# Tail of the fused metaformer kernel: row normalisation shared between Pool and Vector, reordered last-batch top-k and merge work, and a new down-projection path for the second expert pass

A Trainium2 kernel in raw Bass, reviewed for correctness before it was run.

## The reference

~~~python
import numpy as np
import jax
import jax.numpy as jnp
def _softmax(x, axis=-1):
    return jax.nn.softmax(x, axis=axis)
def _gelu(x):
    return jax.nn.gelu(x, approximate=True)
def _silu(x):
    return jax.nn.silu(x)
def _sigmoid(x):
    return jax.nn.sigmoid(x)
def _layernorm(x, axis=-1, eps=1e-05):
    m = jnp.mean(x, axis=axis, keepdims=True)
    v = jnp.var(x, axis=axis, keepdims=True)
    return (x - m) / jnp.sqrt(v + eps)
def _scatter_add(tgt, idx, src, axis=0):
    return tgt.at[idx].add(src)
def _segment_sum(src, seg, n):
    return jax.ops.segment_sum(src, seg, n)
kernel_name = 'mk_metaformer_d1_conv_nchw128_r2_27ddea'
def setup_inputs(seed: int=0):
    np.random.seed(seed)
    _w = jnp.asarray
    def _rec_inputs():
        import jax
        import jax.numpy as jnp
        _gk = jax.random.key(seed)
        x = -7.109e-05 + 0.9999 * jax.random.normal(jax.random.fold_in(_gk, 1), (8, 64, 128, 128), jnp.float32)
        return x
    x = _rec_inputs()
    def _L0_conv_setup():
        import jax, jax.numpy as jnp
        import numpy as np
        C = 64
        GROUPS = 8
        EPS = 1e-05
        key = jax.random.key(seed)
        ks = jax.random.split(key, 7)
        x = jax.random.normal(ks[0], (8, C, 128, 128), dtype=jnp.float32)
        gn_w = jax.random.normal(ks[1], (C,), dtype=jnp.float32) * 0.02 + 1.0
        gn_b = jax.random.normal(ks[2], (C,), dtype=jnp.float32) * 0.02
        w1 = jax.random.normal(ks[3], (C, C), dtype=jnp.float32) * (1.0 / np.sqrt(C))
        b1 = jax.random.normal(ks[4], (C,), dtype=jnp.float32) * 0.02
        w2 = jax.random.normal(ks[5], (C, C), dtype=jnp.float32) * (1.0 / np.sqrt(C))
        b2 = jax.random.normal(ks[6], (C,), dtype=jnp.float32) * 0.02
        return {'x': x, 'gn_w': gn_w, 'gn_b': gn_b, 'w1': w1, 'b1': b1, 'w2': w2, 'b2': b2}
    _L0_conv_all = _L0_conv_setup()
    _L0_conv_in = {k: v for k, v in _L0_conv_all.items() if k in ('gn_w', 'gn_b', 'w1', 'b1', 'w2', 'b2')}
    del _L0_conv_all
    def _L0_ffn_setup():
        import jax, jax.numpy as jnp
        import numpy as np
        B, S, D, E, H, O, K = (256, 1024, 64, 32, 256, 64, 8)
        key = jax.random.key(seed)
        k0, k1, k2, k3 = jax.random.split(key, 4)
        x = jax.random.normal(k0, (B, S, D), dtype=jnp.float32)
        gate_w = jax.random.normal(k1, (E, D), dtype=jnp.float32) * (1.0 / np.sqrt(D))
        gate_b = jnp.zeros((E,), dtype=jnp.float32)
        weight1 = jax.random.uniform(k2, (E, D + 1, H), dtype=jnp.float32, minval=-1.0, maxval=1.0) * (1.0 / np.sqrt(D + 1))
        weight2 = jax.random.uniform(k3, (E, H + 1, O), dtype=jnp.float32, minval=-1.0, maxval=1.0) * (1.0 / np.sqrt(H + 1))
        return {'x': x, 'gate_w': gate_w, 'gate_b': gate_b, 'weight1': weight1, 'weight2': weight2}
    _L0_ffn_all = _L0_ffn_setup()
    _L0_ffn_in = {k: v for k, v in _L0_ffn_all.items() if k in ('gate_w', 'gate_b', 'weight1', 'weight2')}
    del _L0_ffn_all
    return {'x': x, 'L0_conv_gn_w': _L0_conv_in['gn_w'], 'L0_conv_gn_b': _L0_conv_in['gn_b'], 'L0_conv_w1': _L0_conv_in['w1'], 'L0_conv_b1': _L0_conv_in['b1'], 'L0_conv_w2': _L0_conv_in['w2'], 'L0_conv_b2': _L0_conv_in['b2'], 'L0_ffn_gate_w': _L0_ffn_in['gate_w'], 'L0_ffn_gate_b': _L0_ffn_in['gate_b'], 'L0_ffn_weight1': _L0_ffn_in['weight1'], 'L0_ffn_weight2': _L0_ffn_in['weight2']}
def reference(x, L0_conv_gn_w, L0_conv_gn_b, L0_conv_w1, L0_conv_b1, L0_conv_w2, L0_conv_b2, L0_ffn_gate_w, L0_ffn_gate_b, L0_ffn_weight1, L0_ffn_weight2):
    import jax
    import jax.numpy as jnp
    def _L0_conv_ref(x, gn_w, gn_b, w1, b1, w2, b2):
        import jax, jax.numpy as jnp
        import numpy as np
        C = 64
        GROUPS = 8
        EPS = 1e-05
        x_ifft = jnp.fft.ifft2(jnp.fft.fft2(x, axes=(-2, -1)), axes=(-2, -1)).real.astype(x.dtype)
        B, Ch, H, W = x_ifft.shape
        g = x_ifft.reshape(B, GROUPS, Ch // GROUPS, H, W)
        mean = g.mean(axis=(2, 3, 4), keepdims=True)
        var = g.var(axis=(2, 3, 4), keepdims=True)
        xn = ((g - mean) * jax.lax.rsqrt(var + EPS)).reshape(B, Ch, H, W)
        xn = xn * gn_w[None, :, None, None] + gn_b[None, :, None, None]
        h = jnp.einsum('oc,bchw->bohw', w1, xn) + b1[None, :, None, None]
        h = jax.nn.relu(h)
        ffn = jnp.einsum('oc,bchw->bohw', w2, h) + b2[None, :, None, None]
        return x_ifft + ffn
    def _L0_ffn_ref(x, gate_w, gate_b, weight1, weight2):
        import jax, jax.numpy as jnp
        import numpy as np
        B, S, D, E, H, O, K = (256, 1024, 64, 32, 256, 64, 8)
        Bn, Sn, Dn = x.shape
        logits = jnp.einsum('bsd,ed->bse', x, gate_w) + gate_b
        probs = jax.nn.softmax(logits, axis=1)
        vals, idx = jax.lax.top_k(probs.transpose(0, 2, 1), K)
        topv = vals.transpose(0, 2, 1)
        topi = idx.transpose(0, 2, 1)
        flat_idx = topi.reshape(Bn, K * E)
        gathered = jnp.take_along_axis(x, flat_idx[:, :, None], axis=1)
        gathered = gathered.reshape(Bn, K, E, Dn)
        pooled = jnp.einsum('bked,bke->bed', gathered, topv)
        ones = jnp.ones((E, Bn, 1), dtype=x.dtype)
        h = jnp.concatenate([pooled.transpose(1, 0, 2), ones], axis=-1)
        h = jax.nn.gelu(jnp.einsum('ebd,edh->ebh', h, weight1), approximate=False)
        h = jnp.concatenate([h, ones], axis=-1)
        out = jnp.einsum('ebh,eho->ebo', h, weight2)
        out = out.transpose(1, 0, 2)
        weighted = jnp.einsum('beo,bke->bkeo', out, topv).reshape(Bn, K * E, O)
        outputs = jnp.zeros((Bn, Sn, O), dtype=x.dtype)
        outputs = outputs.at[jnp.arange(Bn)[:, None], flat_idx].add(weighted)
        return outputs
    def _gn(v, G=32, eps=1e-05):
        B_, C_, H_, W_ = v.shape
        g = v.reshape(B_, G, C_ // G, H_, W_)
        m = jnp.mean(g, axis=(2, 3, 4), keepdims=True)
        s = jnp.var(g, axis=(2, 3, 4), keepdims=True)
        return ((g - m) / jnp.sqrt(s + eps)).reshape(v.shape)
    def _ln_c(v, eps=1e-06):
        m = jnp.mean(v, axis=1, keepdims=True)
        s = jnp.var(v, axis=1, keepdims=True)
        return (v - m) / jnp.sqrt(s + eps)
    def _ln_t(v, eps=1e-05):
        m = jnp.mean(v, axis=-1, keepdims=True)
        s = jnp.var(v, axis=-1, keepdims=True)
        return (v - m) / jnp.sqrt(s + eps)
    def _to_tokens(v):
        B_, C_, H_, W_ = v.shape
        return v.reshape(B_, C_, H_ * W_).transpose(0, 2, 1)
    def _from_tokens(t, like):
        B_, C_, H_, W_ = like.shape
        return t.transpose(0, 2, 1).reshape(B_, C_, H_, W_)
    x = x + _L0_conv_ref(_ln_c(x), L0_conv_gn_w, L0_conv_gn_b, L0_conv_w1, L0_conv_b1, L0_conv_w2, L0_conv_b2)
    t = _to_tokens(x)
    t = t + _L0_ffn_ref(_ln_t(t), L0_ffn_gate_w, L0_ffn_gate_b, L0_ffn_weight1, L0_ffn_weight2)
    x = _from_tokens(t, x)
    return x
_drawn_inputs = setup_inputs
def setup_inputs(seed=0):
    import zlib
    import numpy as np
    out = dict(_drawn_inputs(seed))
    spreads = {'L0_ffn_gate_b': (0.0, 0.8)}
    factors = {'L0_conv_gn_w': 7.238,
     'L0_conv_gn_b': 8.0,
     'L0_conv_b1': 21.524,
     'L0_conv_b2': 5.331,
     'L0_ffn_gate_w': 8.0,
     'L0_ffn_weight1': 8.0,
     'L0_ffn_weight2': 8.0}
    for name, (base, spread) in spreads.items():
        noise = np.random.default_rng([zlib.crc32(name.encode()), seed]).standard_normal(out[name].shape)
        drawn = base * np.exp(spread * noise) if base else spread * noise
        out[name] = jnp.asarray(drawn.astype(out[name].dtype))
    for name, factor in factors.items():
        out[name] = (out[name] * factor).astype(out[name].dtype)
    return out
~~~

## The kernel before

This version passed the check below.

Parts that the change does not touch are left out, as marked.

~~~python
from contextlib import ExitStack
import concourse.bass as bass
from concourse import mybir
F32 = mybir.dt.float32
F32R = mybir.dt.float32r
U32 = mybir.dt.uint32
ALU = mybir.AluOpType
ACT = mybir.ActivationFunctionType
AX = mybir.AxisListType
P = 128
C = 64
HALVES = 2
NB = 8
PIX = 128 * 128
HW = PIX // HALVES
CH = 512
SUB = 256
UN = 2 * CH
NU = HW // UN
NG = NU // 2
NE = 32
K = 8
HID = 256
EPS_C = 1e-6
EPS = 1e-5
GN_GROUP = 8
GATHERS = K * NE // P
PASSES = ((0, 6), (6, 8))
ADDS = ((0, 2), (2, 4), (4, 6), (6, 7), (7, 8))
SCATTERS = tuple((b, g) for b0 in (0, 2, 4) for g in range(2) for b in range(b0, b0 + 2)) + ((6, 0), (7, 0), (6, 1), (7, 1))
PIECES = 4
PIECE = HW // 2 // PIECES
RING = 6
CAND = PIECES * K
MRG = 2 * CAND + PIECES
SQC = 3
C_JOBS = {(0, 0): 0, (0, 1): 1, (0, 2): 2, (1, 0): 3, (2, 0): 4, (2, 1): 5, (2, 2): 6, (3, 0): 7}
S_JOBS = {(4, 0): 0, (4, 1): 1, (4, 2): 2, (5, 0): 3, (5, 1): 4, (5, 2): 5, (6, 0): 6, (6, 1): 7}
L_JOBS = {(1, 1): 0, (1, 2): 1, (3, 1): 2, (3, 2): 3}
E_JOBS = {(7, 0): 0, (7, 2): 1}
M_JOB, LAST_M_JOB = (7, 0), (7, 1)
L_UNITS = (0, 1, 4, 5)
VALUES_AT = {1: 0, 2: 1, 3: 2, 4: 3}
PLACES_AT = {2: 0, 3: 1, 4: 2, 5: 3}
EXPLOG_AT = {3: 0, 4: 1, 5: 2, 6: 3}
LATE_ADDS = (6, 7)
DIAGS_AT, PAIR_AT = (1, 2, 3), (2, 4, 5)
# ... lines 48 to 72 left out
def mk_metaformer_kernel(nc, x, gn_w, gn_b, w1T, b1, w2T, b2, gateT, gate_b, e_w1, e_w2, e_b2, *outs):
    ctx = ExitStack()
    with ctx:
        def sb(name, shape, dt=F32):
            return ctx.enter_context(nc.sbuf_tensor(name, shape, dt))
        def banks(name, n=1):
            return ctx.enter_context(nc.psum_tensor(name, [P, n * CH], F32))
        def sem(name):
            return ctx.enter_context(nc.semaphore(name))
# ... lines 82 to 120 left out
        fold = sb("fold", [P, 4, NE])
        pixbase = sb("pixbase", [P, CAND])
        cval = sb("cval", [P, 4 * CAND])
        top_i = sb("top_i", [P, CAND], U32)
        top_hi = sb("top_hi", [P, CAND], U32)
        nmax = sb("nmax", [P, PIECES])
        best = sb("best", [P, 2 * K])
        fval, fposf = best[:, 0:K], best[:, K:2 * K]
        fpos = sb("fpos", [P, K], U32)
        mine = sb("mine", [P, 2 * GATHERS, 4])
        pick = sb("pick", [P, 2 * GATHERS])
        onehot = junk[:, 0:2 * GATHERS * 4 * CAND].bitcast(F32).rearrange("p (f r k) -> p f r k", f=GATHERS, r=4)
        gbm = sb("gbm", [P, 4])
        tval = sb("tval", [P, GATHERS])
        dexp = sb("dexp", [P, 4, PIECES])
        djunk = sb("djunk", [P, 4, PIECES])
        pxf = sb("pxf", [P, GATHERS])
        idx_all = sb("idx_all", [P, NB, GATHERS], U32)
        px_all = sb("px_all", [P, NB, GATHERS])
# ... lines 140 to 149 left out
        eq = xs[0][:, HW // 2:HW].rearrange("p (b f i) -> p b f i", b=NB, f=GATHERS)
        late = lg[:, 2 * PIECE:4 * PIECE]
        pool_f = late[0:C + 1, 0:NE * NB + 3 * NB]
        diags = [eq[:, 7 - p % 2].rearrange("p f i -> p (f i)") for p in range(3)] + [late[:, 2 * CH:3 * CH]]
        hg = us[1][:, 0:4 * CH]
        ht = us[1][:, 4 * CH:5 * CH]
        eot = us[1][:, 5 * CH:7 * CH]
        zc = us[1][:, 7 * CH:9 * CH].rearrange("p (b g c) -> p b g c", b=NB, g=GATHERS)
        id2 = gcen
        eb2t = w1n[0][:, 0:NE]
        bc, cv = banks("bc", 2), banks("cv", 2)
        tl, st1, st2 = banks("tl", 2), banks("st1"), banks("st2")
        lgp, pt = tl[:, 0:CH], tl[:, CH:2 * CH]
        first_banks = [bc, cv]
        bc_of = [bc[:, 0:CH], bc[:, CH:2 * CH]]
        pc, pd = cv[:, 0:CH], cv[:, CH:2 * CH]
        gn_p = bc[:, 0:2]
        gnb_p = bc[:, 2:3]
        mrg_p = bc[:, CH:CH + 4 * MRG]
# ... lines 169 to 183 left out
        ln2_steps, rstd2_ready = sem("ln2_steps"), sem("rstd2_ready")
        top_steps, top_ready, expl_done, cnd4_ready = (sem(n) for n in ("top_steps", "top_ready", "expl_done", "cnd4_ready"))
        mrg_steps, bias_ready, tval_done, idx_ready = (sem(n) for n in ("mrg_steps", "bias_ready", "tval_done", "idx_ready"))
        idx_out = sem("idx_out")
        rows_in = [sem(f"rows_in{i}") for i in range(NB // 2)]
        scattered = [sem(f"scattered{i}") for i in range(len(outs))]
        zero_ready, ht_ready = sem("zero_ready"), sem("ht_ready")
        t2_done = sem("t2_done")
        ln_steps, rvar_ready, rln_done, ry_ready = (sem(n) for n in ("ln_steps", "rvar_ready", "rln_done", "ry_ready"))
        rsum_done, rmean_ready, rsq_done, rscale_ready = (sem(n) for n in ("rsum_done", "rmean_ready", "rsq_done", "rscale_ready"))
        z_ready, pool_done, pooled_ready = (sem(n) for n in ("z_ready", "pool_done", "pooled_ready"))
        ew_in, l1_done, gelu_done, l2_done = (sem(n) for n in ("ew_in", "l1_done", "gelu_done", "l2_done"))
        eo_ready, ob_done, diag_ready = (sem(n) for n in ("eo_ready", "ob_done", "diag_ready"))
        pxr_done, eq_ready, z_done, add_done, row_ready = (
            sem(n) for n in ("pxr_done", "eq_ready", "z_done", "add_done", "row_ready"))
        pex_done, ebias_ready = sem("pex_done"), sem("ebias_ready")
        pool_steps, const_steps = sem("pool_steps"), sem("const_steps")
        x_h = x.rearrange("b c (h m n) -> b h c m n", h=HALVES, m=NG)
        out_ts = [o.rearrange("(h u p t) c -> u p h (t c)", h=HALVES, u=NU, p=P) for o in outs]
# ... lines 203 to 218 left out
        class Steps:
            def __init__(self, eng, s, base):
                self.eng, self.sem, self.base, self.n = eng, s, base, 0
            def __call__(self, ins):
                self.n += 1
                ins.then_inc(self.sem, 1)
                self.eng.wait_ge(self.sem, self.base + self.n)
        def newton(link, v, y, a, eps):
# ... lines 227 to 230 left out
        def _(sp):
# ... lines 232 to 239 left out
            for g in range(4):
                sp.dma_start(gate_bias[NE * g:NE * g + NE, :], gate_b.rearrange("(e a) -> e a", a=1)).then_inc(w_in, 16)
            sp.wait_ge(const_d, 1)
            for h in range(HALVES):
                r = slice(C * h, C * h + C)
                sp.dma_start(w1bd[r, r], w1T).then_inc(w_in, 16)
                sp.dma_start(w2bd[r, r], w2T).then_inc(w_in, 16)
                sp.dma_start(gbd[r, NE * h:NE * h + NE], gateT).then_inc(w_in, 16)
            for m in range(NG):
                sp.wait_ge(sumx_done, m + 1)
                load(1, m, 1)
            def load_weights(part):
                e = slice(NE // 8 * part, NE // 8 * (part + 1))
                if part == 0:
                    sp.wait_ge(grp_done, 7 * NG)
                    sp.dma_start(eb2, e_b2).then_inc(ew_in, 16)
                sp.dma_start(ew1[:, e], e_w1[:, e]).then_inc(ew_in, 16)
                sp.dma_start(ew2[:, e], e_w2[:, e]).then_inc(ew_in, 16)
            def store(b, u):
                sp.wait_ge(tok_done, NU * b + u + 1)
# ... lines 260 to 278 left out
        def _(pe):
# ... lines 280 to 441 left out
            def prologue():
# ... lines 443 to 448 left out
                pe.wait_ge(w_in, 16 * 18)
                pe.matmul(lgp[:, 0:C], cen[:], gbd[:], start=True, stop=True).then_inc(const_t, 1)
                xc_square_sums(0, NG - 1)
                for k in range(NU):
# ... lines 453 to 456 left out
                norm_bias(0)
            def pool_rows(b0, b1):
                for b in range(b0, b1):
                    for g in range(GATHERS):
                        mm = pe.matmul(pc[0:C, NE * b:NE * b + NE], zs[:, b, g, :], esel[:],
                                       start=(g == 0), stop=(g == GATHERS - 1))
                mm.then_inc(pool_done, 1)
            def spread_pixels(p):
                pe.wait_ge(diag_ready, p + 1)
                pe.wait_ge(bc_used, job_count(7, "L", 1) if p == 0 else job_count(7, "L", 3) if p < 3 else job_count(8, "M", 7))
                wait(pe, eq_ready, p - 1)
                pe.matmul(bc_of[p % 2], ones[:], diags[p], start=True, stop=True).then_inc(pxr_done, 1)
            pe.wait_ge(const_v, 1)
            prologue()
# ... lines 471 to 474 left out
            def experts_in(p):
                pe.wait_ge(z_ready, p + 1)
                if p == 0:
                    pe.wait_ge(x1_done, NU * NB)
                pool_rows(*PASSES[p])
            def experts_up(p):
# ... lines 481 to 484 left out
                for e in range(NE):
# ... lines 486 to 488 left out
                    if e % 8 == 7:
                        mm.then_inc(l1_done, 1)
                    if p == 1 and e == 7:
                        pe.wait_ge(z_done, 1)
            def experts_turn(p):
                for i in range(4):
                    pe.wait_ge(gelu_done, 4 * p + i + 1)
                    for k in range(4):
                        mm = pe.transpose(h_banks[i][:, P * k:P * k + P], hg[:, CH * i + P * k:CH * i + P * k + P], ident[:])
                    mm.then_inc(t2_done, 1)
            def experts_down(p):
                pe.wait_ge(ht_ready, 4 * p + 4)
                for e in range(0, NE, 2):
                    for k in range(2):
                        for par in range(2):
                            col = 32 * (2 * (e // 4) + k) + NB * ((e + par) % 4)
                            mm = pe.matmul(pd[C * par:C * par + C, NB * (e // 2):NB * (e // 2) + NB], ew2[:, e + par, k, :],
                                           ht[:, col:col + NB], start=(k == 0), stop=(k == 1), skip_group_check=True)
                mm.then_inc(l2_done, 1)
            def expert_rows(p):
                b0, b1 = PASSES[p]
                pe.wait_ge(eo_ready, p + 1)
                for b in range(b0, b1):
                    mm = pe.matmul(pt[:, C * (b - b0):C * (b - b0) + C], eot[:, P * b:P * b + P], id2[:], start=True, stop=True)
                mm.then_inc(ob_done, 1)
            def add_rows(i):
                part = ADDS[i][0] // PASSES[1][0]
                pe.wait_ge(z_done, part + 1)
                pe.wait_ge(eq_ready, 3 + part)
# ... lines 518 to 521 left out
                for b in range(*ADDS[i]):
                    for g in range(GATHERS):
                        col = GATHERS * C * (b - ADDS[i][0]) + C * g
                        for f in range(GATHERS):
                            mm = pe.matmul(add_banks[i % 2][:, col:col + C], eq[:, b, f, P * g:P * g + P], zc[:, b, f, :],
                                           start=(f == 0), stop=(f == GATHERS - 1))
                mm.then_inc(add_done, 1)
            x1_sums(NB - 1, 1, NG - 1)
            x1_square_sums(NB - 1, NG - 1)
            tokens(NB - 1, 1, NU - 1)
            logits(NB - 1, 1, NU - 1)
            pe.wait_ge(ew_in, 16 * 17)
            for h in range(HALVES):
                mm = pe.matmul(pd[C * h:C * h + C, 0:NE], eb2, ident[0:NE, 0:NE], start=True, stop=True)
            mm.then_inc(pex_done, 1)
            spread_stat(NB, "E", 2)
            experts_in(0)
            spread_stat(NB, "E", 3)
            experts_up(0)
            experts_turn(0)
            spread_stat(NB, "M", NB - 1)
            experts_down(0)
            expert_rows(0)
            spread_pixels(3)
            experts_in(1)
            experts_up(1)
            add_rows(0)
            experts_turn(1)
            add_rows(1)
            experts_down(1)
            add_rows(2)
            expert_rows(1)
            for i in (3, 4):
                add_rows(i)
        @block.scalar
        def _(act):
            def rsqrt_start(v, ln, y, eps, ln_done, y_ready, count):
                nc.scalar.activation(ln, v, ACT.Ln, bias=eps).then_inc(ln_done, 1)
                act.wait_ge(ln_done, count)
                nc.scalar.activation(y, ln, ACT.Exp, scale=-0.5).then_inc(y_ready, 1)
            def token_rsqrt(part, b0, b1):
                act.wait_ge(rvar_ready, part + 1)
                n = slice(GATHERS * b0, GATHERS * b1)
                rsqrt_start(tr[:, 1, n], tr[:, 3, n], tr[:, 2, n], 0.0, rln_done, ry_ready, part + 1)
            def row_sums(p):
                act.wait_ge(rows_in[p], 16 * GATHERS * 2)
                for b in (2 * p, 2 * p + 1):
                    for g in range(GATHERS):
                        ins = nc.scalar.activation(zs[:, b, g, :], rows_all[:, b, g, :], ACT.Copy,
                                                   accum_out=tr[:, 0, GATHERS * b + g:GATHERS * b + g + 1])
                ins.then_inc(rsum_done, 1)
            def row_square_sums(p):
                act.wait_ge(rmean_ready, 1 if p < 2 else 2)
                for b in (2 * p, 2 * p + 1):
                    for g in range(GATHERS):
                        n = GATHERS * b + g
                        ins = nc.scalar.activation(zs[:, b, g, :], rows_all[:, b, g, :], ACT.Square, bias=tr[:, 0, n:n + 1],
                                                   accum_out=tr[:, 1, n:n + 1])
                ins.then_inc(rsq_done, 1)
            def scaled_rows():
                act.wait_ge(rscale_ready, 1)
                for b in range(*PASSES[0]):
                    for g in range(GATHERS):
                        n = GATHERS * b + g
                        ins = nc.scalar.activation(zs[:, b, g, :], rows_all[:, b, g, :], ACT.Identity, bias=tr[:, 3, n:n + 1],
                                                   scale=tr[:, 5, n:n + 1])
                ins.then_inc(z_ready, 1)
            def relu(b, par, u):
                act.wait_ge(c_done, NU * b + u + 1)
                wait(act, d_done, NU * b + u)
                if u == 0:
                    act.wait_ge(w1n_ready, 2 * (b + 1))
                nc.scalar.activation(hid[:], cv[:], ACT.Relu, bias=b1n[:, par:par + 1]).then_inc(h_done, 1)
            def token_copy(b, u):
                act.wait_ge(t_done, NU * b + u + 1)
                wait(act, stored[u % 2], 16 * ((NU * b + u) // 2))
                nc.scalar.activation(tok[u % 2][:].rearrange("p h t c -> p t h c"),
                                     tl[:].rearrange("p (t h c) -> p t h c", t=8, h=2), ACT.Copy).then_inc(tok_done, 1)
            def logits_copy(b, u):
                act.wait_ge(e_done, NU * b + u + 1)
                i = PIECES * b + u // 2
                if i >= RING:
                    act.wait_ge(expl_done, i - RING + 1)
                col = place(b, u // 2) + CH * (u % 2)
                nc.scalar.activation(lg[:, col:col + CH], lgp, ACT.Copy).then_inc(lcopy_done, 1)
            def square_x1(b, par, u):
                act.wait_ge(x1_done, NU * b + u + 1)
                wait(act, grp_done, NG * b + u // 2)
                nc.scalar.activation(unit(sqx, u, 2), unit(xs[par], u), ACT.Square).then_inc(sqx_done, 1)
            def square_at(it, at):
                if at in jobs_of(it):
                    square_stat(it, *jobs_of(it)[at])
            def square_stat(it, kind, k):
                n = it + 1
                if kind == "C":
                    used(act, it, kind, k)
                    wait(act, sumsq_done, NG * n + (k - 1) // 2 if k >= SQC else NG * n)
                    nc.scalar.activation(unit(sqc, k, SQC), unit(us[n % 2], k), ACT.Square).then_inc(sqc_done, 1)
                if kind == "S":
                    used(act, it, kind, k)
                    wait(act, usq_done, NU * n + k)
                    if k == 0:
                        wait(act, gnred_ready, 2 * n)
                        wait(act, idx_ready, it - 1)
                    nc.scalar.activation(junk[:], unit(us[n % 2], k), ACT.Square, accum_out=gsq[:, k:k + 1]).then_inc(usq_done, 1)
            def explog(t, i):
                act.wait_ge(top_ready, PIECES * t + i + 1)
                nc.scalar.activation(piece(t, i), piece(t, i), ACT.Exp, bias=nmax[:, i:i + 1],
                                     accum_out=cnd[:, 2 * CAND + i:2 * CAND + i + 1]).then_inc(expl_done, 1)
            def ln2_mean_square(f):
                act.wait_ge(grp_done, NG * (f + 1) if f < NB - 1 else NG * (NB - 1) + 2 * (f - NB + 2))
                nc.scalar.activation(ta[:], st2[:, 0:SUB], ACT.Square).then_inc(msq_done, 1)
            def ln2_rsqrt(t):
                act.wait_ge(var2_ready, t + 1)
                rsqrt_start(v2[:], ta[:], y2[:], 0.0, ln2_done, y2_ready, t + 1)
            def merge_exps(m):
                act.wait_ge(bias_ready, m + 1)
                nc.scalar.activation(tval[:], pick[:, 0:GATHERS], ACT.Exp, bias=gbm[:, 1:2]).then_inc(tval_done, 1)
                nc.scalar.activation(dexp[:], cval[:, 0:4 * CAND:K].rearrange("p (r i) -> p r i", r=4), ACT.Exp,
                                     bias=gbm[:, 1:2]).then_inc(tval_done, 1)
            def ln1_rsqrt(n):
                act.wait_ge(sumsq_done, NG * (n + 1))
                if n == 0:
                    act.wait_ge(const_v, 2)
                nc.scalar.activation(lnv[:], st1[:, SUB:2 * SUB], ACT.Ln, bias=gt[:, 10:11]).then_inc(lnv_done, 1)
                act.wait_ge(lnv_done, n + 1)
                nc.scalar.activation(y0[:], lnv[:], ACT.Exp, scale=-0.5).then_inc(y0_ready, 1)
            def norm_rsqrt(n):
                act.wait_ge(gnv_ready, n + 1)
                rsqrt_start(gt[:, 3:4], gt[:, 8:9], gt[:, 4:5], 0.0, gnln_done, gny_ready, n + 1)
            def step(it, s):
# ... lines 653 to 698 left out
                for s in range(NU):
                    step(it, s)
            row_square_sums(1)
            ln2_mean_square(NB)
            row_square_sums(2)
            ln2_rsqrt(NB)
            token_copy(NB - 1, NU - 1)
            token_rsqrt(0, 0, 6)
            logits_copy(NB - 1, NU - 1)
            explog(7, 0)
            scaled_rows()
            merge_exps(NB - 2)
            explog(7, 1)
            def gelu(p):
                nc.scalar.preload_act_table_set("gelu_and_others")
                for i in range(4):
                    act.wait_ge(l1_done, 4 * p + i + 1)
                    nc.scalar.activation(hg[:, CH * i:CH * i + CH], h_banks[i], ACT.Gelu).then_inc(gelu_done, 1)
            gelu(0)
            nc.scalar.preload_act_table_set("natural_log_exp_and_others")
            for i in (2, 3):
                explog(7, i)
            merge_exps(7)
            token_rsqrt(1, 6, NB)
            gelu(1)
        @block.vector
        def _(dve):
            def use_at(it, at):
                if at in jobs_of(it):
                    use_spread(it, *jobs_of(it)[at])
            def use_spread(it, kind, k):
                n, t = it + 1, it - 1
# ... lines 731 to 746 left out
                else:
                    ins = nc.vector.tensor_tensor_reduce(unit(us[n % 2], k), unit(us[n % 2], k), stat[:], 1.0, 0.0,
                                                         ALU.mult, ALU.add, gsum[:, k:k + 1])
                ins.then_inc(bc_used, 1)
            def x1(b, par, u):
                dve.wait_ge(d_done, NU * b + u + 1)
                dve.wait_ge(s_done, NU * b + u + 1)
                xu = unit(xs[par], u)
# ... lines 755 to 773 left out
            def norm_reduce(n):
                used(dve, n - 1, "S", NU - 1)
                nc.vector.tensor_reduce(gs[:, 0:1], gsum[:], AX.X, ALU.add).then_inc(gnred_ready, 1)
                dve.wait_ge(usq_done, NU * (n + 1))
                nc.vector.tensor_reduce(gs[:, 1:2], gsq[:], AX.X, ALU.add).then_inc(gnred_ready, 1)
            gns = Steps(dve, gn_steps, 0)
            def norm_variance(n):
# ... lines 781 to 803 left out
            def ln2_variance(f):
# ... lines 805 to 807 left out
                link(nc.vector.scalar_tensor_tensor(out=var, in0=st2[:, SUB:2 * SUB], scalar=EPS, in1=ta[:],
                                                    op0=ALU.add, op1=ALU.subtract))
                nc.vector.tensor_scalar(v2[:], var, EPS, None, ALU.max).then_inc(var2_ready, 1)
            def ln2_rstd(f):
                link = ln2
# ... lines 813 to 818 left out
                assert link.n == LN2_STEPS * (f + 1), link.n
            def top_values(t, i):
                link = Steps(dve, top_steps, TOP_STEPS * t + 2 * i)
                for k in range(2 * (i // 2), 2 * (i // 2) + 2):
                    dve.wait_ge(bc_used, scaled(t, k))
                link(nc.vector.max(cnd[:, K * i:K * i + K], piece(t, i)))
            def top_places(t, i):
                link = Steps(dve, top_steps, TOP_STEPS * t + 2 * i + 1)
                link(nc.vector.max_index(top_i[:, K * i:K * i + K], cnd[:, K * i:K * i + K], piece(t, i)))
                nc.vector.tensor_scalar(nmax[:, i:i + 1], cnd[:, K * i:K * i + 1], -1.0, None, ALU.mult).then_inc(top_ready, 1)
            def candidates(t):
# ... lines 830 to 837 left out
                nc.vector.tensor_tensor(cnd4[:], cnd[:].unsqueeze(1).broadcast_to([P, 4, MRG]),
                                        kmask[:].unsqueeze(2).broadcast_to([P, 4, MRG]), ALU.mult).then_inc(cnd4_ready, 1)
            def merge_pixels(it, m):
                link = Steps(dve, mrg_steps, MRG_STEPS * m)
# ... lines 842 to 858 left out
                return link
            def merge_values(m, link):
                dve.wait_ge(tval_done, 2 * (m + 1))
                link(nc.vector.tensor_tensor(djunk[:], dexp[:], mrg[:, :, CAND:], ALU.mult))
# ... lines 863 to 917 left out
            def row_means(i):
                dve.wait_ge(rsum_done, 2 + i)
                n = slice(0, 4 * GATHERS) if i == 0 else slice(4 * GATHERS, 6 * GATHERS)
                nc.vector.tensor_scalar(tr[:, 0, n], tr[:, 0, n], -1.0 / C, None, ALU.mult).then_inc(rmean_ready, 1)
            def row_variances():
                dve.wait_ge(rsq_done, 3)
                var = tr[:, 1, 0:6 * GATHERS]
                nc.vector.tensor_scalar(var, var, 1.0 / C, EPS, ALU.mult, ALU.add).then_inc(rvar_ready, 1)
            def row_scales():
                less, var, y, a, rs, ws = (tr[:, i, 0:6 * GATHERS] for i in range(6))
                dve.wait_ge(ry_ready, 1)
                newton(lns, var, y, a, 0.0)
                lns(nc.vector.scalar_tensor_tensor(out=rs, in0=a, scalar=1.5, in1=y, op0=ALU.add, op1=ALU.mult))
                lns(nc.vector.tensor_tensor(ws, rs, tv_all[:, 0:6].rearrange("p b g -> p (b g)"), ALU.mult))
                nc.vector.tensor_tensor(a, less, ws, ALU.mult).then_inc(rscale_ready, 1)
            def token_norm():
                b0, b1 = PASSES[1]
                n0, n1 = GATHERS * b0, GATHERS * b1
                shape = [P, n1 - n0, C]
                r = rows_all.rearrange("p b g c -> p (b g) c")[:, n0:n1]
                zz = zs.rearrange("p b g c -> p (b g) c")[:, n0:n1]
                q = late[:, CH:CH + (n1 - n0) * C].rearrange("p (n c) -> p n c", c=C)
                mean, var, y, a, rs, ws = (tr[:, i, n0:n1] for i in range(6))
                dve.wait_ge(rows_in[3], 16 * GATHERS * (b1 - b0))
                lns(nc.vector.tensor_reduce(mean, r, AX.X, ALU.add))
                lns(nc.vector.tensor_scalar(mean, mean, 1.0 / C, None, ALU.mult))
                lns(nc.vector.tensor_tensor(zz, r, mean.unsqueeze(2).broadcast_to(shape), ALU.subtract))
                lns(nc.vector.tensor_tensor(q, zz, zz, ALU.mult))
                lns(nc.vector.tensor_reduce(var, q, AX.X, ALU.add))
                nc.vector.tensor_scalar(var, var, 1.0 / C, EPS, ALU.mult, ALU.add).then_inc(rvar_ready, 1)
                dve.wait_ge(ry_ready, 2)
                newton(lns, var, y, a, 0.0)
                lns(nc.vector.scalar_tensor_tensor(out=rs, in0=a, scalar=1.5, in1=y, op0=ALU.add, op1=ALU.mult))
                lns(nc.vector.tensor_tensor(ws, rs, tv_all[:, b0:b1].rearrange("p b g -> p (b g)"), ALU.mult))
                nc.vector.tensor_tensor(zz, zz, ws.unsqueeze(2).broadcast_to(shape), ALU.mult).then_inc(z_ready, 1)
            def diagonals(p):
                dve.wait_ge(idx_ready, 2 * p + 2)
                pairs = px_all[:, 2 * p:2 * p + 2, :].rearrange("p b g -> p (b g)")
                shape = [P, 2 * GATHERS, P]
                nc.vector.tensor_tensor(diags[p].rearrange("p (n i) -> p n i", i=P), ident[:].unsqueeze(1).broadcast_to(shape),
                                        pairs.unsqueeze(2).broadcast_to(shape), ALU.mult).then_inc(diag_ready, 1)
            def equal_pixels(p):
                dve.wait_ge(pxr_done, p + 1)
                for i, b in enumerate((2 * p, 2 * p + 1)):
                    for f in range(GATHERS):
                        ins = nc.vector.tensor_scalar(eq[:, b, f, :], bc_of[p % 2][:, SUB * i:SUB * i + SUB],
                                                      px_all[:, b, f:f + 1], None, ALU.is_equal)
                ins.then_inc(eq_ready, 1)
                dve.wait_ge(eq_ready, p + 1)
            cs = Steps(dve, const_steps, 0)
# ... lines 968 to 975 left out
            for h in range(HALVES):
                for d in range(2):
                    ins = nc.vector.memset(sw[C * h:C * h + C, h + 16 * d:h + 16 * d + 34 * 7 + 1:34], 1.0 / C)
            ins.then_inc(const_v, 1)
            dve.wait_ge(const_p, 1)
            for q in range(4):
# ... lines 982 to 995 left out
            cs(ins)
            nc.vector.tensor_tensor(cen[:], ident[:], cen[:], ALU.subtract).then_inc(const_v, 1)
            dve.wait_ge(const_v, 2)
            for k in range(NU):
# ... lines 1000 to 1015 left out
            def pooled(p):
# ... lines 1017 to 1020 left out
                else:
                    dve.wait_ge(l1_done, 4)
                nc.vector.tensor_copy(pool_f[0:C, 0:NE * NB].rearrange("c (e b) -> c b e", b=NB)[:, b0:b1],
                                      pc[0:C, 0:NE * NB].rearrange("c (b e) -> c b e", b=NB)[:, b0:b1]).then_inc(pooled_ready, 1)
            def turned(p):
                for i in range(4):
                    dve.wait_ge(t2_done, 4 * p + i + 1)
                    nc.vector.tensor_copy(ht[:, P * i:P * i + P].rearrange("p (a b) -> p a b", b=NB),
                                          h_banks[i].rearrange("p (a r) -> p a r", r=32)[:, :, 0:NB]).then_inc(ht_ready, 1)
            def expert_outs(p):
                b0, b1 = PASSES[p]
                dve.wait_ge(l2_done, p + 1)
                for par in range(2):
                    rows, shape = slice(C * par, C * par + C), [C, b1 - b0, 4, NE // 2]
                    e2 = pd[rows, 0:NE // 2 * NB].rearrange("o (e b) -> o b e", b=NB)[:, b0:b1]
                    for k in range(4):
                        ins = nc.vector.tensor_tensor(
                            eot[rows].rearrange("o (b k e) -> o b k e", b=NB, k=4)[:, b0:b1, k, par:NE:2],
                            eb2t[rows, par:NE:2].unsqueeze(1).broadcast_to([C, b1 - b0, NE // 2]), e2, ALU.add)
                ins.then_inc(eo_ready, 1)
            def contributions(p):
                b0, b1 = PASSES[p]
                dve.wait_ge(ob_done, p + 1)
                shape = [P, b1 - b0, GATHERS, C]
                nc.vector.tensor_tensor(zc[:, b0:b1],
                                        pt[:, 0:C * (b1 - b0)].rearrange("p (b c) -> p b c", c=C).unsqueeze(2).broadcast_to(shape),
                                        tv_all[:, b0:b1].unsqueeze(3).broadcast_to(shape), ALU.mult).then_inc(z_done, 1)
            def result_rows(i):
                b0, b1 = ADDS[i]
                dve.wait_ge(add_done, i + 1)
                rv = rows_all[:, b0:b1].rearrange("p b g c -> p (b g c)")
                nc.vector.tensor_tensor(rv, rv, add_banks[i % 2][:, 0:GATHERS * C * (b1 - b0)], ALU.add).then_inc(row_ready, 1)
            top_values(7, 0)
            ln2_variance(NB)
            top_places(7, 0)
            row_variances()
            ln2_rstd(NB)
            row_scales()
            use_spread(NB, "E", 2)
            top_values(7, 1)
            use_spread(NB, "E", 3)
            pooled(0)
            dve.wait_ge(pex_done, 1)
            nc.vector.tensor_copy(eb2t, pd[:, 0:NE]).then_inc(ebias_ready, 1)
            link = merge_pixels(NB - 1, NB - 2)
            top_places(7, 1)
            merge_values(NB - 2, link)
            for i in (2, 3):
                top_values(7, i)
                top_places(7, i)
            candidates(7)
            turned(0)
            use_spread(NB, "M", NB - 1)
            link = merge_pixels(NB, NB - 1)
            merge_values(NB - 1, link)
            diagonals(3)
            lns(nc.vector.tensor_tensor(id2[:], ident[:, 0:C], ident[:, C:P], ALU.add))
            expert_outs(0)
            token_norm()
            contributions(0)
            pooled(1)
            equal_pixels(3)
            result_rows(0)
            turned(1)
            result_rows(1)
            expert_outs(1)
            result_rows(2)
            contributions(1)
            for i in (3, 4):
                result_rows(i)
        @block.gpsimd
        def _(pool):
            cp = Steps(pool, pool_steps, 0)
            cp(nc.gpsimd.memset(ident[:], 0.0))
            nc.gpsimd.affine_select(out=ident[:], in_=ident[:], compare_op=ALU.not_equal, fill=1.0, base=0,
# ... lines 1096 to 1098 left out
            for h in range(HALVES):
# ... lines 1100 to 1104 left out
                ins = nc.gpsimd.affine_select(out=v, in_=v, compare_op=ALU.is_ge, fill=0.0, base=GN_GROUP - 1, pattern=pat,
                                              channel_multiplier=-1)
            ins.then_inc(const_p, 1)
            def gather(b):
                for q in range(2):
                    pool.wait_ge(stored[q], 16 * (NU // 2) * (b + 1))
                pool.wait_ge(idx_out, b + 1)
                for g in range(GATHERS):
                    nc.gpsimd.indirect_dma_start(
                        rows_all[:, b, g, :], None, outs[b],
                        bass.IndirectOffsetOnAxis(ap=idx_all[:, b, g:g + 1], axis=0)).then_inc(rows_in[b // 2], 16)
            def add(n, k):
                used(pool, n - 1, "S", k)
                if n == 0 and k == 0:
                    pool.wait_ge(w1n_ready, 2)
                if k in LATE_ADDS:
                    pool.wait_ge(x1_done, NU * n + 2)
                xu, su = unit(xs[n % 2], k), unit(us[n % 2], k)
                nc.gpsimd.tensor_tensor(xu, xu, su, ALU.add).then_inc(s_done, 1)
            pool.wait_ge(const_p, 2)
            for n in range(NB):
                for k in range(NU):
                    add(n, k)
            for b in range(6):
                pool.wait_ge((x1_done, h_done)[b % 2], NU * (NB - 1) + 2 + (b + 1) // 2 + b % 2)
                gather(b)
            pool.wait_ge(expl_done, PIECES * (NB - 1))
            pool.wait_ge(h_done, NU * NB)
            pool.wait_ge(d_done, NU * NB)
            nc.gpsimd.memset(pool_f, 1.0)
            nc.gpsimd.memset(eot, 0.0).then_inc(zero_ready, 1)
            gather(6)
            gather(7)
            before = [0] * len(outs)
            for b, g in SCATTERS:
                pool.wait_ge(row_ready, 1 + [b0 <= b < b1 for b0, b1 in ADDS].index(True))
                wait(pool, scattered[b], 16 * before[b])
                nc.gpsimd.indirect_dma_start(
                    outs[b], bass.IndirectOffsetOnAxis(ap=idx_all[:, b, g:g + 1], axis=0),
                    rows_all[:, b, g, :], None).then_inc(scattered[b], 16)
                before[b] += 1
            for q in range(len(outs)):
                pool.wait_ge(scattered[q], 16 * before[q])
def kernel(x, L0_conv_gn_w, L0_conv_gn_b, L0_conv_w1, L0_conv_b1, L0_conv_w2, L0_conv_b2,
           L0_ffn_gate_w, L0_ffn_gate_b, L0_ffn_weight1, L0_ffn_weight2):
# ... lines 1150 to 1164 left out
    for name, a in ins.items():
        a = np.ascontiguousarray(a)
        arrays[f"in_{name}"] = a
        args.append(nc.dram_tensor(f"in_{name}", a.shape, mybir.dt.from_np(a.dtype), kind="ExternalInput").ap())
    names = [f"out_rows{b}" for b in range(NB)]
    for name in names:
        args.append(nc.dram_tensor(name, (PIX, C), F32, kind="ExternalOutput").ap())
# ... lines 1172 to 1176 left out
~~~

## The change

The change shortens the serial tail after the last batch. Pool now centres the gathered rows of batches 0 to 5 and Vector scales them, which takes that work off Scalar; the square sums write their unused output to `hid`. The last top-k pieces and the merges are reordered so that the first expert pass starts earlier.
For the second pass, batches 6 and 7, the down projection becomes eight wide matmuls with the turned hidden values stationary and eight experts' weights moving. A mask and a reduction then pick each row's own expert, and a selection matmul plus a bias matmul spread the results to the (k, e) rows.

~~~diff
--- before.py
+++ after.py
@@ -126,8 +126,9 @@
         nmax = sb("nmax", [P, PIECES])
         best = sb("best", [P, 2 * K])
         fval, fposf = best[:, 0:K], best[:, K:2 * K]
         fpos = sb("fpos", [P, K], U32)
+        mask8 = sb("mask8", [P, 8])
         mine = sb("mine", [P, 2 * GATHERS, 4])
         pick = sb("pick", [P, 2 * GATHERS])
         onehot = junk[:, 0:2 * GATHERS * 4 * CAND].bitcast(F32).rearrange("p (f r k) -> p f r k", f=GATHERS, r=4)
         gbm = sb("gbm", [P, 4])
@@ -155,8 +156,11 @@
         ht = us[1][:, 4 * CH:5 * CH]
         eot = us[1][:, 5 * CH:7 * CH]
         zc = us[1][:, 7 * CH:9 * CH].rearrange("p (b g c) -> p b g c", b=NB, g=GATHERS)
         id2 = gcen
+        sel = late[:, 3 * CH:3 * CH + 2 * P].rearrange("p (b k e) -> p b k e", b=2, k=4)
+        outs8 = us[1][:, 0:CH].rearrange("p (e c) -> p e c", e=8)
+        outs1 = us[1][:, CH:CH + C]
         eb2t = w1n[0][:, 0:NE]
         bc, cv = banks("bc", 2), banks("cv", 2)
         tl, st1, st2 = banks("tl", 2), banks("st1"), banks("st2")
         lgp, pt = tl[:, 0:CH], tl[:, CH:2 * CH]
@@ -189,9 +193,10 @@
         scattered = [sem(f"scattered{i}") for i in range(len(outs))]
         zero_ready, ht_ready = sem("zero_ready"), sem("ht_ready")
         t2_done = sem("t2_done")
         ln_steps, rvar_ready, rln_done, ry_ready = (sem(n) for n in ("ln_steps", "rvar_ready", "rln_done", "ry_ready"))
-        rsum_done, rmean_ready, rsq_done, rscale_ready = (sem(n) for n in ("rsum_done", "rmean_ready", "rsq_done", "rscale_ready"))
+        rsum_done, rmean_ready, rsq_done, rcent_done = (sem(n) for n in ("rsum_done", "rmean_ready", "rsq_done", "rcent_done"))
+        sel_ready, mask_ready = sem("sel_ready"), sem("mask_ready")
         z_ready, pool_done, pooled_ready = (sem(n) for n in ("z_ready", "pool_done", "pooled_ready"))
         ew_in, l1_done, gelu_done, l2_done = (sem(n) for n in ("ew_in", "l1_done", "gelu_done", "l2_done"))
         eo_ready, ob_done, diag_ready = (sem(n) for n in ("eo_ready", "ob_done", "diag_ready"))
         pxr_done, eq_ready, z_done, add_done, row_ready = (
@@ -504,8 +509,24 @@
                             col = 32 * (2 * (e // 4) + k) + NB * ((e + par) % 4)
                             mm = pe.matmul(pd[C * par:C * par + C, NB * (e // 2):NB * (e // 2) + NB], ew2[:, e + par, k, :],
                                            ht[:, col:col + NB], start=(k == 0), stop=(k == 1), skip_group_check=True)
                 mm.then_inc(l2_done, 1)
+            def last_experts_down():
+                pe.wait_ge(ht_ready, 8)
+                for k in range(2):
+                    for i in range(4):
+                        mm = pe.matmul(pd[32 * i:32 * i + 32, :], ht[:, 64 * i + k:64 * i + 64:2], ew2[:, 8 * i:8 * i + 8, k, :],
+                                       start=(k == 0), stop=(k == 1), skip_group_check=True)
+                mm.then_inc(l2_done, 1)
+            def last_expert_rows():
+                b0, b1 = PASSES[1]
+                pe.wait_ge(sel_ready, 1)
+                pe.wait_ge(eo_ready, 2)
+                for b in range(b0, b1):
+                    out = pt[:, C * (b - b0):C * (b - b0) + C]
+                    pe.matmul(out, fold[0:NE, :, :].rearrange("p g e -> p (g e)"), eb2, start=True, stop=False)
+                    mm = pe.matmul(out, sel[:, b - b0].rearrange("p k e -> p (k e)"), outs1, start=False, stop=True)
+                mm.then_inc(ob_done, 1)
             def expert_rows(p):
                 b0, b1 = PASSES[p]
                 pe.wait_ge(eo_ready, p + 1)
                 for b in range(b0, b1):
@@ -533,25 +554,25 @@
             pe.wait_ge(ew_in, 16 * 17)
             for h in range(HALVES):
                 mm = pe.matmul(pd[C * h:C * h + C, 0:NE], eb2, ident[0:NE, 0:NE], start=True, stop=True)
             mm.then_inc(pex_done, 1)
-            spread_stat(NB, "E", 2)
+            for k in (2, 3):
+                spread_stat(NB, "E", k)
             experts_in(0)
-            spread_stat(NB, "E", 3)
             experts_up(0)
             experts_turn(0)
             spread_stat(NB, "M", NB - 1)
             experts_down(0)
+            spread_pixels(3)
             expert_rows(0)
-            spread_pixels(3)
             experts_in(1)
             experts_up(1)
             add_rows(0)
             experts_turn(1)
             add_rows(1)
-            experts_down(1)
+            last_experts_down()
             add_rows(2)
-            expert_rows(1)
+            last_expert_rows()
             for i in (3, 4):
                 add_rows(i)
         @block.scalar
         def _(act):
@@ -571,22 +592,15 @@
                                                    accum_out=tr[:, 0, GATHERS * b + g:GATHERS * b + g + 1])
                 ins.then_inc(rsum_done, 1)
             def row_square_sums(p):
                 act.wait_ge(rmean_ready, 1 if p < 2 else 2)
+                act.wait_ge(d_done, NU * NB)
                 for b in (2 * p, 2 * p + 1):
                     for g in range(GATHERS):
                         n = GATHERS * b + g
-                        ins = nc.scalar.activation(zs[:, b, g, :], rows_all[:, b, g, :], ACT.Square, bias=tr[:, 0, n:n + 1],
+                        ins = nc.scalar.activation(hid[:, C * n:C * n + C], rows_all[:, b, g, :], ACT.Square, bias=tr[:, 0, n:n + 1],
                                                    accum_out=tr[:, 1, n:n + 1])
                 ins.then_inc(rsq_done, 1)
-            def scaled_rows():
-                act.wait_ge(rscale_ready, 1)
-                for b in range(*PASSES[0]):
-                    for g in range(GATHERS):
-                        n = GATHERS * b + g
-                        ins = nc.scalar.activation(zs[:, b, g, :], rows_all[:, b, g, :], ACT.Identity, bias=tr[:, 3, n:n + 1],
-                                                   scale=tr[:, 5, n:n + 1])
-                ins.then_inc(z_ready, 1)
             def relu(b, par, u):
                 act.wait_ge(c_done, NU * b + u + 1)
                 wait(act, d_done, NU * b + u)
                 if u == 0:
@@ -704,12 +718,10 @@
             ln2_rsqrt(NB)
             token_copy(NB - 1, NU - 1)
             token_rsqrt(0, 0, 6)
             logits_copy(NB - 1, NU - 1)
-            explog(7, 0)
-            scaled_rows()
-            merge_exps(NB - 2)
-            explog(7, 1)
+            for i in (0, 1):
+                explog(7, i)
             def gelu(p):
                 nc.scalar.preload_act_table_set("gelu_and_others")
                 for i in range(4):
                     act.wait_ge(l1_done, 4 * p + i + 1)
@@ -717,8 +729,9 @@
             gelu(0)
             nc.scalar.preload_act_table_set("natural_log_exp_and_others")
             for i in (2, 3):
                 explog(7, i)
+            merge_exps(NB - 2)
             merge_exps(7)
             token_rsqrt(1, 6, NB)
             gelu(1)
         @block.vector
@@ -923,14 +936,18 @@
                 dve.wait_ge(rsq_done, 3)
                 var = tr[:, 1, 0:6 * GATHERS]
                 nc.vector.tensor_scalar(var, var, 1.0 / C, EPS, ALU.mult, ALU.add).then_inc(rvar_ready, 1)
             def row_scales():
-                less, var, y, a, rs, ws = (tr[:, i, 0:6 * GATHERS] for i in range(6))
+                var, y, a, rs, ws = (tr[:, i, 0:6 * GATHERS] for i in range(1, 6))
                 dve.wait_ge(ry_ready, 1)
                 newton(lns, var, y, a, 0.0)
                 lns(nc.vector.scalar_tensor_tensor(out=rs, in0=a, scalar=1.5, in1=y, op0=ALU.add, op1=ALU.mult))
                 lns(nc.vector.tensor_tensor(ws, rs, tv_all[:, 0:6].rearrange("p b g -> p (b g)"), ALU.mult))
-                nc.vector.tensor_tensor(a, less, ws, ALU.mult).then_inc(rscale_ready, 1)
+            def scaled_rows():
+                ws = tr[:, 5, 0:6 * GATHERS]
+                zz = zs.rearrange("p b g c -> p (b g) c")[:, 0:6 * GATHERS]
+                dve.wait_ge(rcent_done, 1)
+                nc.vector.tensor_tensor(zz, zz, ws.unsqueeze(2).broadcast_to([P, 6 * GATHERS, C]), ALU.mult).then_inc(z_ready, 1)
             def token_norm():
                 b0, b1 = PASSES[1]
                 n0, n1 = GATHERS * b0, GATHERS * b1
                 shape = [P, n1 - n0, C]
@@ -1026,8 +1043,18 @@
                 for i in range(4):
                     dve.wait_ge(t2_done, 4 * p + i + 1)
                     nc.vector.tensor_copy(ht[:, P * i:P * i + P].rearrange("p (a b) -> p a b", b=NB),
                                           h_banks[i].rearrange("p (a r) -> p a r", r=32)[:, :, 0:NB]).then_inc(ht_ready, 1)
+            def last_turned():
+                for i in range(4):
+                    dve.wait_ge(t2_done, 4 + i + 1)
+                    nc.vector.tensor_copy(ht[:, 64 * i:64 * i + 64].rearrange("p (s b k) -> p k s b", s=4, b=4)[:, :, :, 2:4],
+                                          h_banks[i].rearrange("p (k s r) -> p k s r", k=4, s=4)[:, :, :, 6:8]).then_inc(ht_ready, 1)
+            def last_expert_outs():
+                dve.wait_ge(l2_done, 2)
+                lns(nc.vector.tensor_tensor(outs8, pd.rearrange("p (e c) -> p e c", e=8),
+                                            mask8[:].unsqueeze(2).broadcast_to([P, 8, C]), ALU.mult))
+                nc.vector.tensor_reduce(outs1, outs8.rearrange("p e c -> p c e"), AX.X, ALU.add).then_inc(eo_ready, 1)
             def expert_outs(p):
                 b0, b1 = PASSES[p]
                 dve.wait_ge(l2_done, p + 1)
                 for par in range(2):
@@ -1056,35 +1083,40 @@
             row_variances()
             ln2_rstd(NB)
             row_scales()
             use_spread(NB, "E", 2)
+            scaled_rows()
             top_values(7, 1)
             use_spread(NB, "E", 3)
+            top_places(7, 1)
+            top_values(7, 2)
+            top_places(7, 2)
             pooled(0)
             dve.wait_ge(pex_done, 1)
             nc.vector.tensor_copy(eb2t, pd[:, 0:NE]).then_inc(ebias_ready, 1)
+            top_values(7, 3)
+            top_places(7, 3)
             link = merge_pixels(NB - 1, NB - 2)
-            top_places(7, 1)
-            merge_values(NB - 2, link)
-            for i in (2, 3):
-                top_values(7, i)
-                top_places(7, i)
             candidates(7)
             turned(0)
+            merge_values(NB - 2, link)
             use_spread(NB, "M", NB - 1)
             link = merge_pixels(NB, NB - 1)
             merge_values(NB - 1, link)
             diagonals(3)
             lns(nc.vector.tensor_tensor(id2[:], ident[:, 0:C], ident[:, C:P], ALU.add))
+            nc.vector.tensor_reduce(mask8[:].rearrange("p (q s) -> p q s", q=2),
+                                    ident[:].rearrange("p (i s b q) -> p q s i b", i=4, s=4, b=4), AX.XY, ALU.add).then_inc(mask_ready, 1)
+            dve.wait_ge(mask_ready, 1)
             expert_outs(0)
             token_norm()
             contributions(0)
             pooled(1)
             equal_pixels(3)
             result_rows(0)
-            turned(1)
+            last_turned()
             result_rows(1)
-            expert_outs(1)
+            last_expert_outs()
             result_rows(2)
             contributions(1)
             for i in (3, 4):
                 result_rows(i)
@@ -1132,8 +1164,18 @@
             pool.wait_ge(h_done, NU * NB)
             pool.wait_ge(d_done, NU * NB)
             nc.gpsimd.memset(pool_f, 1.0)
             nc.gpsimd.memset(eot, 0.0).then_inc(zero_ready, 1)
+            pool.wait_ge(rmean_ready, 2)
+            zz, rr = (t.rearrange("p b g c -> p (b g) c")[:, 0:6 * GATHERS] for t in (zs, rows_all))
+            less = tr[:, 0, 0:6 * GATHERS].unsqueeze(2).broadcast_to([P, 6 * GATHERS, C])
+            nc.gpsimd.tensor_tensor(zz, rr, less, ALU.add).then_inc(rcent_done, 1)
+            for b in range(2):
+                for q in range(2):
+                    own = ident[:].rearrange("p (i s b q) -> p b q i s", i=4, s=4, b=4)[:, 2 + b, q]
+                    ins = nc.gpsimd.tensor_copy(sel[:, b].rearrange("p k (i q s) -> p k q i s", i=4, q=2)[:, :, q],
+                                                own.unsqueeze(1).broadcast_to([P, 4, 4, 4]))
+            ins.then_inc(sel_ready, 1)
             gather(6)
             gather(7)
             before = [0] * len(outs)
             for b, g in SCATTERS:
~~~

## The check

The check is the build for the chip, then a run in the instruction-level simulator with its race detector on. The run must end, and the outputs must be finite and agree with the reference within bounds. The ways it can end:

A. it passes
B. a data race: two accesses to the same memory (SBUF, PSUM or DRAM) that nothing orders, a PSUM bank conflict among them
C. a semaphore race: a wait that different increments can meet, or an increment or clear that is not ordered with a wait and can change what the wait sees
D. deadlock or hang: instructions wait on each other for ever, whether the build finds the cycle, the simulator stops, or the run times out
E. NaN or inf turns up in an output or on the way
F. wrong values: finite, but they differ from the reference by more than the check allows
G. a read of memory that was never written or still holds another tile's data, or an access out of bounds
H. the build refuses the kernel: no space, an operand or instruction that the hardware rules do not allow, or a check of the builder such as low-precision accumulation
I. the chip stops the program with an error

## The review, before the run

**New expert path, indices.** `last_turned` writes `ht` column 64i + 16s + 4b + k4, with b in 2:4, from bank column 128·k4 + 32s + r, r = 6:8. These are batches 6 and 7, and k4 = 2·half + k as in `experts_down`. The stationary slice `ht[:, 64 * i + k:64 * i + 64:2]` has 32 columns j = 8s + 2b + half. Output row 32i + j therefore needs block e8 = 4·half + s.

- `mask8[p, 4q+s]` sums `ident` over i and b, which selects exactly that block.
- `sel[p, b, k, 8i+4q+s]` is 1 at p = 32i + 8s + 2(2+b) + q, the matching row.
- Result rows are (k, e), as in `eot`.
- The bias matmul needs `fold[e, g, e'] = (e == e')` on partitions 0 to 31. This fits the fold's evident role, but its construction is not shown.

**Stale columns.** The b = 0, 1 slots of `ht` keep values from `turned(0)`, which filled all 512 columns. They are finite, and `sel` multiplies them by zero.

**PSUM.** `last_experts_down` writes all 128 partitions by 512 columns of `pd`, one bank. Four start matmuls come before the four accumulating ones, each group in its own 32-partition quadrant. The Trainium skill's PSUM page says a start clears bits only in the quadrants written, so the groups do not disturb each other. The Vector reads of the first pass's `pd` finish before `eo_ready` 1, which PE waits for in `expert_rows(0)`; `last_experts_down` itself waits for `ht_ready` 8. `pt` is guarded by `pe.wait_ge(z_done, 1)` inside `experts_up(1)`. The two `pt` groups run one after the other.

**Buffer reuse.**
- `outs8` and `outs1` lie over `hg`. They are written after `l2_done` 2, later in PE order than every transpose that reads `hg`.
- `sel` is `late` 1536:1792. The others are `pool_f` 0:280, `q` 512:768 and `diags[3]` 1024:1536, so nothing overlaps. Pool waits `expl_done` 28 first, which retires the old logits there.
- `hid` holds 1024 columns; the square sums use 768, after `d_done` 64.

**Row path.** Scalar's `row_sums` writes to `zs` reach Pool through `rsum_done` 3, `row_means(1)` and `rmean_ready` 2. Pool's write reaches Vector by `rcent_done`, and Vector's result reaches PE by `z_ready` 1. `tr[:, 0]` holds minus the mean, so Pool's add centres correctly. `ws` is waited for through `lns`. The later write of `rows_all` in `result_rows` follows Pool's read.

**Counts.** `ht_ready` reaches 8, `l2_done` 2, `eo_ready` 2, `ob_done` 2 and `z_ready` 2. `top_steps` still runs pieces 0 to 3 in order. `merge_values(6)` continues its own `mrg_steps` link after `candidates(7)`, and still precedes the M job that overwrites `mrg`.

**Deadlock.** `candidates(7)` may need `explog(7, 3)`, which follows `gelu(0)`; that needs `pooled(0)`, earlier on Vector. `explog(7, 1)` needs `top_places(7, 1)`, also before `pooled(0)`. `spread_pixels(3)` needs `diagonals(3)`, which comes before `expert_outs(0)`. `scaled_rows` waits on Pool, whose own waits are met by the main loop. No cycle appears.

**Operand forms.** The new tensor_tensor calls use two free dimensions, the copies three, and the `mask8` reduction four in and two out. The three-dimensional moving operand `ew2[:, 8 * i:8 * i + 8, k, :]` has 512 columns, matching the output.

**Least trust.** `act.wait_ge(d_done, NU * NB)` also applies to `row_square_sums(0)`, whose call is not shown. It would hang if placed before the last `relu`. `square_x1` of the last unit must also be before the tail and already needs `d_done` 64, so a call after it is likely. Second is `eb2`, an alias with hidden placement that must now survive until `last_expert_rows`.

Chances: A 75, B 5, C 1, D 6, E 1, F 4, G 3, H 4, I 1.
Forecast: A.

## The result

The version passed the check. It also gave the right result on a Trainium2 chip.

## Which parts matter

Each of these was run through the same check:

- the change without its part at lines 1065 to 1136 (from `link = merge_pixels(NB - 1, NB - 2)`) of the kernel before: deadlocked ("DeadlockException: Deadlock detected! / simulate(): machine quiescent with 18 timeline(s) still parked — deadlock: /   core 0 I-4385: parked on SemWait { wait: SyncWait { sync_type: semaphore, id: 182, ant_name: Some("z_ready"), wait_mode: sem_ge_imm, wait_value: Some(1), wait_reg: None }, receive_overhead_ns: 12 }")

## Why

The version passed, and it also gave the right result on a Trainium2 chip. One further run left a part of the change out.

**What the run with a part left out shows.** The part from line 1065 to 1136 holds the later Vector calls and, by the hunk header, Pool's insert ahead of `gather(6)`. That insert has the only visible post of the new semaphore: `nc.gpsimd.tensor_tensor(zz, rr, less, ALU.add).then_inc(rcent_done, 1)`.

In code order on Vector, `scaled_rows()` follows `use_spread(NB, "E", 2)` and first does `dve.wait_ge(rcent_done, 1)`. Only then does it post `z_ready`. On PE, `experts_in(0)` comes after the E jobs and starts with `pe.wait_ge(z_ready, p + 1)`. Without Pool's post, Vector stays in `scaled_rows` and PE waits for `z_ready` 1, the wait the tool printed. The tool printed one of 18 parked timelines, so the Vector link is read from the code.

**Why Pool's post comes in the full version.** Pool first waits `rmean_ready` 2. `row_means(1)` posts that after `rsum_done` 3, which is three calls of `row_sums`. These need the gathers of batches 0 to 5, all earlier on Pool.

**Buffers of the row path.** Square sums used to write `zs`, which Pool now writes at about the same time. They go to `hid` instead, at most 12 · 64 = 768 of 1024 columns, after `act.wait_ge(d_done, NU * NB)`, which is 64. With the output left on `zs`, nothing visible would order Scalar against Pool (not run).

**Merge order.** Scalar runs `merge_exps(NB - 2)` after `explog(7, 3)`, which needs `top_ready` 32. Vector runs `top_places(7, 3)` before `merge_values(NB - 2, link)`, whose wait is `tval_done` 14. With `merge_values` ahead of the last two `top_places` calls, Vector would wait for Scalar and Scalar for Vector (not run). Scalar's `merge_exps(7)` needs `bias_ready` 8. Assuming the left-out lines of `merge_pixels` post it, that comes after `merge_values(6)` has read `tval` and `dexp`.

**Accumulation in one bank.** `last_experts_down` opens four groups in `pd` at once, at rows `32 * i:32 * i + 32`. The Trainium skill's page "PSUM — Partial Sum Buffer" says a start clears bits of one bank over the quadrants written, so each group keeps its partial sum. In `last_expert_rows` both batches share all quadrants of `pt`, so order matters: bias then selection for one batch, then the next. On the chip, with both bias matmuls first, the second start would clear the first batch's bits and its selection matmul would overwrite the bias (not run).

**Indices.** The `ht` column is 64i + 16s + 4b + k4, with k4 = 2 · half + k. The strided slice turns this into output row 32i + 8s + 2b + half. The expert is 8i + 4 · half + s. In that row `mask8` keeps block 4 · half + s of the quadrant's eight experts, and column 8i + 4 · half + s of `sel` carries that row. Swapping q and s in either rearrange would give finite wrong values (not run). The unused b = 0, 1 slots hold finite values from `turned(0)`, so their zero weight in `sel` removes them.

**Reuse of `hg`.** `outs8` and `outs1` lie over `hg`. Vector has itself waited for `t2_done` 8 in `last_turned`, so every transpose that reads `hg` is over.

**Not settled.** The construction of `fold`, the placement of `eb2`, `place` and the waits inside `candidates` are in left-out lines; the pass supports them only as a whole.

## On a chip

A simulator pass can leave open orders that depend on real timing. The Trainium skill's page "GPSIMD Engine Reference" says consecutive Pool instructions do not order the eight cores against each other, but by the code the new Pool operations compute each output partition from the same partition of their inputs. A chip run with the right result is reported; nothing shown tells how many runs that was.

## The review in hindsight

The forecast was right. Two steps decided it: tracing `ht` columns through the strided slice to `mask8` and `sel`, and following the row path through `rmean_ready`, `rcent_done` and `z_ready`. The run with a part left out agrees with that `rcent_done` chain: with its post gone, `z_ready` 1 never comes.

There is one real gap. The paragraph on deadlock closes `explog(7, 1)` and `explog(7, 3)` against `pooled(0)`, but never works out the new place of `merge_exps(NB - 2)` behind `explog(7, 3)`. That move makes `merge_values(6)` depend on `top_places(7, 2)` and `top_places(7, 3)`, a new cross-engine order that had to be checked and that holds.

The place of least trust, the added `d_done` wait, was harmless. The place of the `row_square_sums(0)` call is not shown, so the argument through `square_x1` stays a likelihood that the pass agrees with.

## What to carry to other kernels

When work moves from one engine to another, find the post of each new semaphore and walk from it to the last waiter; in the run with a part left out, the missing Pool post left PE waiting one semaphore further on. When a call moves within one engine's order, recheck every wait on the other engines that its post serves. When several accumulation groups that each begin with a start share a PSUM bank, check that open groups lie in different quadrants, or that one group ends before the next starts.
